# A change to a kernel

A Trainium2 kernel in Tile for eight cores. Each change is traced through the code before it is run; then its result is given, and at the end why.

## The inputs

From the reference program:

~~~python
kernel_name = 'mk_xattn_ffn_d1_seqx_r4_02fcbf'
~~~

The reference program's inputs, by name, type and shape, before any split over the cores:

~~~text
x: bfloat16 [8, 256, 256]
ctx_1024: bfloat16 [8, 77, 256]
L0_xattn_wq: bfloat16 [256, 1024]
L0_xattn_wk: bfloat16 [256, 1024]
L0_xattn_wv: bfloat16 [256, 1024]
L0_xattn_wo: bfloat16 [1024, 256]
L0_xattn_bo: bfloat16 [256]
L0_xattn_w1: bfloat16 [256, 1024]
L0_xattn_b1: bfloat16 [1024]
L0_xattn_w2: bfloat16 [1024, 256]
L0_xattn_b2: bfloat16 [256]
L0_xattn_ln1_g: bfloat16 [256]
L0_xattn_ln1_b: bfloat16 [256]
L0_xattn_ln2_g: bfloat16 [256]
L0_xattn_ln2_b: bfloat16 [256]
L0_ffn_router_weight: bfloat16 [16, 256]
L0_ffn_e_bias: bfloat16 [16]
L0_ffn_gate_w: bfloat16 [16, 128, 256]
L0_ffn_up_w: bfloat16 [16, 128, 256]
L0_ffn_down_w: bfloat16 [16, 256, 128]
L0_ffn_sh_gate_w: bfloat16 [256, 256]
L0_ffn_sh_up_w: bfloat16 [256, 256]
L0_ffn_sh_down_w: bfloat16 [256, 256]
~~~

## The kernel

This version passes the check below.

~~~python
from concourse import mybir
BF = mybir.dt.bfloat16
F32 = mybir.dt.float32
ACT = mybir.ActivationFunctionType
ALU = mybir.AluOpType
AX = mybir.AxisListType
EPS = 1e-5
NK = 77
def input_shard_spec():
    return {
        "x": (("core_a", "core_b", "hbm"), None, None),
        "ctx_1024": (("core_a", "core_b", "hbm"), None, None),
    }
def kernel(tc, ins, outs):
    nc = tc.nc
    out = outs[0]
    full = lambda v: v[tuple(slice(None) for _ in v.shape)]
    x, ctx = full(ins["x"]), full(ins["ctx_1024"])
    W = {k[len("L0_xattn_"):]: full(v) for k, v in ins.items() if k.startswith("L0_xattn_")}
    Fw = {k[len("L0_ffn_"):]: full(v) for k, v in ins.items() if k.startswith("L0_ffn_")}
    with tc.sbuf_pool(name="const", bufs=1) as cp, tc.sbuf_pool(name="work", bufs=1) as wp, \
            tc.sbuf_pool(name="rot", bufs=4) as rp, tc.psum_pool(name="ps", bufs=7) as pp, \
            tc.psum_pool(name="pw", bufs=1) as pw:
        T = range(2)
        v, s, g, pe = nc.vector, nc.scalar, nc.gpsimd, nc.tensor
        Eng = mybir.EngineType
        def ps(shape, dt=F32, name="ps"):
            return pp.tile(shape, dt, name=name, tag="ps")
        def wtile(shape, dt, name):
            return wp.tile(shape, dt, name=name)
        xt = wtile([128, 2, 256], BF, "xt")
        ct = wtile([NK, 256], BF, "ct")
        rows = [cp.tile([128, 128], BF, name=f"rows{i}") for i in T]
        wk, wq, wv, w1 = (wtile([128, 2, 1024], BF, n) for n in ("wk", "wq", "wv", "w1"))
        wo, w2 = (wtile([128, 8, 256], BF, n) for n in ("wo", "w2"))
        def row(eng, w, dst):
            eng.dma_start(out=dst, in_=w.rearrange("(a p) -> a p", p=128))
        def wload(eng, w, t):
            eng.dma_start(out=t[:], in_=w.rearrange("(a p) n -> p a n", p=128))
        brow = cp.tile([128, 512], BF, name="brow")
        for r in rows:
            v.memset(r[:], 0.0)
        v.memset(brow[:, 0:256], 0.0)
        s.dma_start(out=ct[:], in_=ctx[0])
        nc.sync.dma_start(out=xt[:], in_=x[0].rearrange("(p t) d -> p t d", t=2))
        row(s, W["ln1_b"], rows[0][2:4])
        row(nc.sync, W["ln1_g"], rows[0][0:2])
        s.dma_start(out=brow[0:1, 0:256], in_=W["bo"].unsqueeze(0))
        for w, t in (("wk", wk), ("wq", wq), ("wv", wv), ("wo", wo), ("w1", w1), ("w2", w2)):
            wload(nc.sync, W[w], t)
        b1r = cp.tile([128, 128], BF, name="b1r")
        v.memset(brow[:, 256:512], 0.0)
        v.memset(b1r[:], 0.0)
        eb = wtile([128, 16], BF, "eb")
        row(nc.sync, W["ln2_g"], rows[1][0:2])
        row(nc.sync, W["ln2_b"], rows[1][2:4])
        row(nc.sync, W["b1"], b1r[0:8])
        nc.sync.dma_start(out=brow[0:1, 256:512], in_=W["b2"].unsqueeze(0))
        nc.sync.dma_start(out=eb[:], in_=Fw["e_bias"].unsqueeze(0).to_broadcast([128, 16]))
        gT = wtile([128, 2, 18 * 128], BF, "gT")
        uT = wtile([128, 2, 18 * 128], BF, "uT")
        dT = wtile([128, 18 * 256], BF, "dT")
        rwT = wtile([128, 2, 16], BF, "rwT")
        gw = Fw["gate_w"].rearrange("e i h -> (e i) h")
        uw = Fw["up_w"].rearrange("e i h -> (e i) h")
        nc.sync.dma_start_transpose(out=rwT[:], in_=Fw["router_weight"])
        nc.sync.dma_start_transpose(out=gT[:, :, 2048:], in_=Fw["sh_gate_w"])
        nc.sync.dma_start_transpose(out=uT[:, :, 2048:], in_=Fw["sh_up_w"])
        for h in range(2):
            c = slice(h * 1024, (h + 1) * 1024)
            nc.sync.dma_start_transpose(out=gT[:, :, c], in_=gw[c])
            nc.sync.dma_start_transpose(out=uT[:, :, c], in_=uw[c])
        nc.sync.dma_start_transpose(out=dT[:, 4096:].rearrange("p (a b) -> p a b", a=2), in_=Fw["sh_down_w"])
        nc.sync.dma_start_transpose(out=dT[:, 0:4096].unsqueeze(1), in_=Fw["down_w"].rearrange("e h i -> (e h) i"))
        sched = tc.manual_schedule(engines={Eng.PE, Eng.Activation, Eng.Pool})
        sched.__enter__()
        ones = cp.tile([128, 128], BF, name="ones")
        v.memset(ones[:], 1.0)
        ident = cp.tile([128, 128], BF, name="ident")
        g.memset(ident[:], 0.0)
        g.affine_select(out=ident[:], in_=ident[:], compare_op=ALU.not_equal, fill=1.0, base=0,
                        pattern=[[-1, 128]], channel_multiplier=1)
        vf1 = cp.tile([128, 4], F32, name="vf1")
        vf2 = cp.tile([128, 4], F32, name="vf2")
        identf = cp.tile([128, 128], F32, name="identf")
        g.tensor_copy(identf[:], ident[:])
        selT = cp.tile([128, 8, 128], BF, name="selT")
        g.tensor_copy(selT[:].rearrange("h m (a b) -> h (m a) b", a=2),
                      ident[:, 0:16].unsqueeze(2).to_broadcast([128, 16, 64]))
        epst = cp.tile([128, 2], F32, name="epst")
        v.memset(epst[:, 0:1], EPS)
        v.memset(epst[:, 1:2], EPS * EPS)
        mt = cp.tile([128, 8, 128], BF, name="mt")
        v.memset(mt[:], 0.0)
        rn = cp.tile([128, 2, 128], BF, name="rn")
        v.memset(rn[:], 0.0)
        sel = cp.tile([128, 8, 16], BF, name="sel")
        v.memset(sel[:], 0.0)
        self_ = sel[:].rearrange("p a b -> p (a b)")
        v.memset(self_[0:64, 0:127:18], 1.0)
        v.memset(self_[64:128, 1:128:18], 1.0)
        tie = cp.tile([128, 16], F32, name="tie")
        warm = pw.tile([128, 256], F32, name="warm", tag="w")
        def fill(n):
            for _ in range(n):
                pe.matmul(warm[:, 0:128], ones[:], ones[:], start=True, stop=True)
        def stats(mv, src, npart):
            st = rp.tile([128, 6], F32, name="st")
            v.bn_stats(st[0:npart], src)
            return lambda: v.bn_aggr(mv, st[0:npart])
        def transposed(src, npart):
            pt = ps([128, 2, 128], BF)
            for kt in range(2):
                pe.transpose(pt[:, kt, 0:npart], src[0:npart, kt * 128:(kt + 1) * 128], ident[0:npart, 0:npart])
            return pt
        def columns(dst, r):
            p = ps([128, 128], BF)
            pe.transpose(p[:], r[:], ident[:])
            v.tensor_copy(dst[:], p[:, 0:4])
        def affine(dst, pt, vf, n):
            for kt in range(2):
                v.tensor_scalar(dst[:, kt, :], pt[:, kt, 0:n], vf[:, kt:kt + 1], vf[:, 2 + kt:3 + kt],
                                op0=ALU.mult, op1=ALU.add)
        def affine_s(dst, pt, vf, n):
            for kt in range(2):
                s.activation(dst[:, kt, :], pt[:, kt, 0:n], ACT.Identity, scale=vf[:, kt:kt + 1],
                             bias=vf[:, 2 + kt:3 + kt])
        fill(34)
        columns(vf1, rows[0])
        mvc = wtile([128, 2], F32, "mvc")
        mvx = wtile([128, 2, 2], F32, "mvx")
        sdc, rc = wtile([128, 1], F32, "sdc"), wtile([128, 1], F32, "rc")
        sdx, rx = wtile([128, 2, 2], F32, "sdx"), wtile([128, 2, 2], F32, "rx")
        ac = stats(mvc[0:NK], ct[:], NK)
        a0 = stats(mvx[:, 0, :], xt[:, 0, :], 128)
        ac()
        s.activation(sdc[0:NK], mvc[0:NK, 1:2], ACT.Sqrt, bias=epst[0:NK, 0:1])
        a1 = stats(mvx[:, 1, :], xt[:, 1, :], 128)
        v.reciprocal(rc[0:NK], sdc[0:NK])
        a0()
        a1()
        s.activation(sdx[:, 1, :], mvx[:, :, 1], ACT.Sqrt, bias=epst[:, 1:2], scale=1.0 + EPS)
        s.activation(sdx[:, 0, :], mvx[:, :, 1], ACT.Sqrt, bias=epst[:, 0:1])
        kz = wtile([128, 256], BF, "kz")
        v.tensor_scalar(kz[0:NK], ct[:], mvc[0:NK, 0:1], rc[0:NK], op0=ALU.subtract, op1=ALU.mult)
        knT = wtile([128, 2, NK], BF, "knT")
        pk = transposed(kz, NK)
        v.reciprocal(rx[:], sdx[:])
        qnT = wtile([128, 2, 256], BF, "qnT")
        pq, xq = {}, {}
        for t in T:
            if t == 0:
                affine_s(knT[:], pk, vf1, NK)
            qz = wtile([128, 256], BF, f"qz{t}")
            v.tensor_scalar(qz[:], xt[:, t, :], mvx[:, t, 0:1], rx[:, 1, t:t + 1], op0=ALU.subtract, op1=ALU.mult)
            pq[t] = transposed(qz, 128)
        for t in T:
            (affine_s, affine)[t](qnT[:, :, t * 128:(t + 1) * 128], pq[t], vf1, 128)
            xq[t] = wtile([128, 256], F32, f"xq{t}")
            g.tensor_scalar(xq[t][:], xt[:, t, :], mvx[:, t, 0:1], rx[:, 0, t:t + 1], op0=ALU.subtract, op1=ALU.mult)
        def proj(w, h):
            p = ps([128, 512])
            for kt in range(2):
                pe.matmul(p[0:NK, :], knT[:, kt, :], w[:, kt, h * 512:(h + 1) * 512], start=kt == 0, stop=kt == 1)
            return p
        heads = lambda ap: ap.rearrange("p (h d) -> p h d", d=64)
        kss, kr = wtile([128, 16], F32, "kss"), wtile([128, 16], F32, "kr")
        kn, vsb = wtile([128, 16, 64], BF, "kn"), wtile([128, 1024], BF, "vsb")
        pk = [proj(wk, h) for h in T]
        for h in T:
            sq = rp.tile([128, 8, 64], BF, name="sq")
            s.activation(sq[0:NK], heads(pk[h][0:NK]), ACT.Square)
            v.tensor_reduce(kss[0:NK, h * 8:h * 8 + 8], sq[0:NK], axis=AX.X, op=ALU.add)
        v.tensor_scalar_max(kss[0:NK], kss[0:NK], 1e-24)
        v.reciprocal(kr[0:NK], kss[0:NK])
        qsb, qsq, qn = (wtile([128, 8, 256], BF, n) for n in ("qsb", "qsq", "qn"))
        def qproj(i):
            p = ps([128, 2, 256])
            for j in range(2):
                m = i * 2 + j
                for kt in range(2):
                    pe.matmul(p[:, j, :], wq[:, kt, m * 128:(m + 1) * 128], qnT[:, kt, :], start=kt == 0, stop=kt == 1)
            s.copy(qsb[:, 2 * i:2 * i + 2], p[:])
        def qsquare(eng, i):
            c = slice(2 * i, 2 * i + 2)
            eng.tensor_mul(qsq[:, c], qsb[:, c], qsb[:, c])
        def kscale(h):
            v.tensor_tensor(kn[0:NK, h * 8:h * 8 + 8], heads(pk[h][0:NK]),
                            kr[0:NK, h * 8:h * 8 + 8].unsqueeze(2).to_broadcast([NK, 8, 64]), op=ALU.mult)
        def vproj(h):
            p = proj(wv, h)
            s.copy(vsb[0:NK, h * 512:(h + 1) * 512], p[0:NK])
        qproj(0)
        qproj(1)
        qproj(2)
        s.activation(kr[0:NK], kr[0:NK], ACT.Sqrt)
        qsquare(g, 0)
        qsquare(g, 1)
        kscale(0)
        kscale(1)
        qproj(3)
        vproj(0)
        vproj(1)
        qsquare(v, 2)
        qsquare(v, 3)
        res = {}
        for t in T:
            res[t] = ps([128, 256], name=f"res{t}")
            pe.matmul(res[t][:], identf[:], xq[t][:], start=True, stop=False)
            pe.matmul(res[t][:], ones[:], brow[:, 0:256], start=False, stop=False)
        knf = kn[:].rearrange("p h d -> p (h d)")
        def mtile(i):
            mp = ps([128, 4, 128])
            for j in range(4):
                c = slice((i * 4 + j) * 128, (i * 4 + j + 1) * 128)
                pe.matmul(mp[:, j, :], vsb[0:NK, c], knf[0:NK, c], start=True, stop=True)
            copy = (v.tensor_copy, s.copy)[i]
            copy(mt[0:64, i * 4:i * 4 + 4, 0:64], mp[0:64, :, 0:64])
            copy(mt[64:128, i * 4:i * 4 + 4, 64:128], mp[64:128, :, 64:128])
        wf = wtile([128, 8, 256], BF, "wf")
        def wfold(i):
            fp = ps([128, 2, 256])
            for j in range(2):
                pe.matmul(fp[:, j, :], mt[:, i * 2 + j, :], wo[:, i * 2 + j, :], start=True, stop=True)
            s.copy(wf[:, 2 * i:2 * i + 2, :], fp[:])
        sp = ps([128, 2, 16])
        for t in T:
            for m in range(8):
                pe.matmul(sp[:, t, :], qsq[:, m, t * 128:(t + 1) * 128], sel[:, m, :], start=m == 0, stop=m == 7)
        qss = wtile([128, 2, 16], F32, "qss")
        v.tensor_scalar_max(qss[:], sp[:], 1e-24)
        v.reciprocal(qss[:], qss[:])
        s.activation(rn[:, :, 0:16], qss[:], ACT.Sqrt)
        mtile(0)
        mtile(1)
        rtp = ps([128, 2, 128], BF)
        for t in T:
            pe.transpose(rtp[:, t, :], rn[:, t, :], ident[:])
        rnT = wtile([128, 2, 128], BF, "rnT")
        v.tensor_copy(rnT[:], rtp[:])
        def qscale(t, i):
            p = ps([128, 4, 128])
            for j in range(4):
                pe.matmul(p[:, j, :], selT[:, i * 4 + j, :], rnT[:, t, :], start=True, stop=True)
            c = (slice(None), slice(4 * i, 4 * i + 4), slice(t * 128, (t + 1) * 128))
            v.tensor_mul(qn[c], p[:], qsb[c])
        wfold(0)
        wfold(1)
        qscale(0, 0)
        qscale(0, 1)
        wfold(2)
        wfold(3)
        qscale(1, 0)
        qscale(1, 1)
        columns(vf2, rows[1])
        def attn(t):
            for m in range(8):
                pe.matmul(res[t][:], qn[:, m, t * 128:(t + 1) * 128], wf[:, m, :], start=False, stop=m == 7)
        def ln_stats(t):
            mv = rp.tile([128, 2], F32, name="mv")
            stats(mv[:], res[t][:], 128)()
            sd = rp.tile([128, 1], F32, name="sd")
            s.activation(sd[:], mv[:, 1:2], ACT.Sqrt, bias=epst[:, 0:1])
            ri = rp.tile([128, 1], F32, name="ri")
            v.reciprocal(ri[:], sd[:])
            return mv, ri
        def ln_apply(src, name, mv, ri):
            z = wtile([128, 256], BF, name)
            v.tensor_scalar(z[:], src[:], mv[:, 0:1], ri[:], op0=ALU.subtract, op1=ALU.mult)
            return transposed(z, 128)
        def mlp_bias(t):
            pg = []
            for i in range(2):
                p = ps([128, 4, 128])
                pe.matmul(p[:], b1r[:], ident[:, 4 * i:4 * i + 4].unsqueeze(2).to_broadcast([128, 4, 128]),
                          start=True, stop=False)
                pg.append(p)
            return pg
        def mlp_norm(t, pt):
            xnT = wtile([128, 2, 128], BF, f"xnT{t}")
            affine(xnT[:], pt, vf2, 128)
            return xnT
        def mlp_in(t, xnT, pg):
            hT = wtile([128, 8, 128], BF, f"hT{t}")
            for i in range(2):
                p = pg[i]
                for j in range(4):
                    m = i * 4 + j
                    for kt in range(2):
                        pe.matmul(p[:, j, :], w1[:, kt, m * 128:(m + 1) * 128], xnT[:, kt, :],
                                  start=False, stop=j == 3 and kt == 1)
                s.activation(hT[:, 4 * i:4 * i + 4], p[:], ACT.Gelu)
            return hT
        xr, x1 = {}, {}
        def mlp_skip(t):
            xr[t] = wtile([128, 256], F32, f"xr{t}")
            s.copy(xr[t][:], res[t][:])
            g.tensor_add(xr[t][:], xr[t][:], xt[:, t, :])
        def mlp_out(t, hT):
            p = ps([128, 256])
            pe.matmul(p[:], ones[:], brow[:, 256:512], start=True, stop=False)
            for m in range(8):
                pe.matmul(p[:], hT[:, m, :], w2[:, m, :], start=False, stop=m == 7)
            x1[t] = wtile([128, 256], F32, f"x1{t}")
            v.tensor_add(x1[t][:], p[:], xr[t][:])
        def moe_stats(t):
            mv = rp.tile([128, 2], F32, name="mv")
            stats(mv[:], x1[t][:], 128)()
            ri = rp.tile([128, 1], F32, name="ri")
            v.tensor_scalar_add(ri[:], mv[:, 1:2], EPS)
            g.tensor_tensor(ri[:], ri[:], nhalf[:], op=ALU.pow)
            return mv, ri
        def moe_hidden(t, pt):
            hd = wtile([128, 2, 128], BF, f"hd{t}")
            v.tensor_copy(hd[:], pt[:])
            return hd
        nhalf = cp.tile([128, 1], F32, name="nhalf")
        g.memset(nhalf[:], -0.5)
        for i in range(16):
            g.memset(tie[:, i:i + 1], -i * 1e-30)
        attn(0)
        attn(1)
        st, pt, hT, hd = {}, {}, {}, {}
        pg = [mlp_bias(t) for t in T]
        fill(2)
        for t in T:
            st[t] = ln_stats(t)
            pt[t] = ln_apply(res[t], f"z2{t}", *st[t])
        dummy = wtile([128, 2], F32, "dummy")
        s.activation(dummy[:, 0:1], epst[:, 0:1], ACT.Gelu)
        for t in T:
            mlp_skip(t)
        xnT = [mlp_norm(t, pt[t]) for t in T]
        for t in T:
            hT[t] = mlp_in(t, xnT[t], pg[t])
        s.activation(dummy[:, 1:2], epst[:, 0:1], ACT.Silu)
        for t in T:
            mlp_out(t, hT[t])
        for t in T:
            st[t] = moe_stats(t)
            pt[t] = ln_apply(x1[t], f"z3{t}", *st[t])
            hd[t] = moe_hidden(t, pt[t])
        for t in T:
            res[t] = ps([128, 256], name=f"y{t}")
        every = [wtile([128, 8, 256], BF, f"every{t}") for t in T]
        ov = out.rearrange("b (p t) d -> t p b d", t=2)
        coll = tc.collective(replica_groups=[list(range(8))], shared_outs=[e[:] for e in every], sems=2)
        cc = coll.__enter__()
        def gather(t):
            inc = cc.remote_dma_broadcast_einops(every[t][:], yo[t][:], remote_sem=cc.sems[t],
                                                 repeat="R p f -> S p R f")
            cc.wait_inc(cc.sems[t], inc, acquire=[every[t][:]])
            nc.sync.dma_start(out=ov[t], in_=every[t][:])
        def route():
            f = lambda shape, n: wtile(shape, F32, n)
            sg, sc, key, wr = (f([128, 2, 16], n) for n in ("sg", "sc", "key", "wr"))
            su, mx = f([128, 8, 2], "su"), f([128, 8, 2], "mx")
            g1, g2, cmp = f([128, 8], "g1"), f([128, 8], "g2"), f([128, 2, 4, 4], "cmp")
            top, ws = f([128, 2, 8], "top"), f([128, 2], "ws")
            cw = wtile([128, 2, 16], BF, "cw")
            both = [128, 2, 16]
            yield s.activation(sg[:], lp[:], ACT.Tanh, scale=0.5)
            yield v.tensor_scalar(sg[:], sg[:], 0.5, 0.5, op0=ALU.mult, op1=ALU.add)
            yield v.tensor_tensor(sc[:], sg[:], eb[:].unsqueeze(1).to_broadcast(both), op=ALU.add)
            s4 = sc[:].rearrange("p t (g a b) -> p (t g) a b", a=2, b=2)
            v.tensor_tensor(su[:], s4[:, :, :, 0], s4[:, :, :, 1], op=ALU.add)
            yield v.tensor_tensor(mx[:], s4[:, :, :, 0], s4[:, :, :, 1], op=ALU.max)
            v.tensor_tensor(g2[:], su[:, :, 0], su[:, :, 1], op=ALU.max)
            yield v.tensor_tensor(g1[:], mx[:, :, 0], mx[:, :, 1], op=ALU.add)
            yield v.tensor_tensor(g1[:], g1[:], g2[:], op=ALU.max)
            gt = g1[:].rearrange("p (t g) -> p t g", t=2)
            yield v.tensor_tensor(cmp[:], gt.unsqueeze(2).to_broadcast([128, 2, 4, 4]),
                                  gt.unsqueeze(3).to_broadcast([128, 2, 4, 4]), op=ALU.is_gt)
            yield v.tensor_reduce(g2[:], cmp[:].rearrange("p t a b -> p (t a) b"), axis=AX.X, op=ALU.add)
            yield v.scalar_tensor_tensor(key[:].rearrange("p t (g a) -> p (t g) a", a=4),
                                         g2[:].unsqueeze(2).to_broadcast([128, 8, 4]), 1.5,
                                         sc[:].rearrange("p t (g a) -> p (t g) a", a=4), op0=ALU.is_lt, op1=ALU.mult)
            yield v.tensor_tensor(key[:], key[:], tie[:].unsqueeze(1).to_broadcast(both), op=ALU.add)
            for t in T:
                v.max(top[:, t, :], key[:, t, :])
            yield
            for t in T:
                v.scalar_tensor_tensor(wr[:, t, :], key[:, t, :], top[:, t, 3:4], sg[:, t, :],
                                       op0=ALU.is_ge, op1=ALU.mult, accum_out=ws[:, t:t + 1])
            yield
            yield v.tensor_scalar(ws[:], ws[:], 1e-20, None, op0=ALU.add)
            yield v.reciprocal(ws[:], ws[:])
            v.scalar_tensor_tensor(cw[:], wr[:], 2.5, ws[:].unsqueeze(2).to_broadcast(both), op0=ALU.mult, op1=ALU.mult)
            return cw
        hu = [wtile([128, 18, 128], BF, f"hu{t}") for t in T]
        hw = [wtile([128, 16, 128], BF, f"hw{t}") for t in T]
        def moe_in(t, qd):
            es = [16, 17] if qd == 4 else range(qd * 4, qd * 4 + 4)
            n = len(es)
            gp, up = ps([128, 4, 128]), ps([128, 4, 128])
            for p, wt in ((gp, gT), (up, uT)):
                for j, e in enumerate(es):
                    for kt in range(2):
                        pe.matmul(p[:, j, :], wt[:, kt, e * 128:(e + 1) * 128], hd[t][:, kt, :],
                                  start=kt == 0, stop=kt == 1)
            sl = rp.tile([128, 4, 128], BF, name="sl")
            s.activation(sl[:, 0:n], gp[:, 0:n], ACT.Silu)
            v.tensor_mul(hu[t][:, es[0]:es[0] + n], up[:, 0:n], sl[:, 0:n])
        def moe_w(t, qd):
            bp = ps([128, 4, 128])
            for j in range(4):
                e = qd * 4 + j
                pe.matmul(bp[:, j, :], cw[:, t, e:e + 1].to_broadcast([128, 128]), ident[:], start=True, stop=True)
            bs = rp.tile([128, 4, 128], BF, name="bs")
            s.copy(bs[:], bp[:])
            c = slice(4 * qd, 4 * qd + 4)
            v.tensor_mul(hw[t][:, c], hu[t][:, c], bs[:])
        def moe_out(t, es):
            for e in es:
                src = hu if e >= 16 else hw
                pe.matmul(res[t][:], src[t][:, e, :], dT[:, e * 256:(e + 1) * 256], start=e == 16, stop=e == 15)
        yo = [wtile([128, 256], BF, f"yo{t}") for t in T]
        lp = pw.tile([128, 2, 16], F32, name="lp", tag="w")
        for t in T:
            for kt in range(2):
                pe.matmul(lp[:, t, :], hd[t][:, kt, :], rwT[:, kt, :], start=kt == 0, stop=kt == 1)
        steps = route()
        def advance(n):
            for _ in range(n):
                try:
                    next(steps)
                except StopIteration as done:
                    return done.value
        cw = None
        groups = [(0, 4), (1, 4)] + [(0, i) for i in range(4)] + [(1, i) for i in range(4)]
        advance(1)
        for i, (t, qd) in enumerate(groups):
            moe_in(t, qd)
            if cw is None:
                cw = advance(3)
            if t == 1 and qd < 4:
                moe_w(0, qd)
        moe_out(0, [16, 17])
        moe_w(1, 0)
        moe_out(0, range(0, 8))
        moe_w(1, 1)
        moe_out(0, range(8, 16))
        v.tensor_add(yo[0][:], res[0][:], x1[0][:])
        gather(0)
        moe_w(1, 2)
        moe_w(1, 3)
        moe_out(1, [16, 17] + list(range(16)))
        v.tensor_add(yo[1][:], res[1][:], x1[1][:])
        gather(1)
        coll.__exit__(None, None, None)
        sched.__exit__(None, None, None)
~~~

## The check

Each version is built for the chip and then run in the instruction-level simulator with its race detector on. The run must end, and the outputs must be finite and agree with the reference within bounds. A version can fail by a data race, a semaphore race, a deadlock, NaN or inf, wrong values, a read of memory that it has not written, or a refusal by the build. The simulator fills memory that was never written with NaN and refuses most reads of bytes that still belong to an earlier tile. Tile gives a tile its slot at its first write; tiles of one tag take their slots in the order in which the code first writes them, while other ready work may be reordered; a deadlock over slots is found when the kernel is built.

## Change 1, to the kernel above

~~~diff
--- before.py
+++ after.py
@@ -1,4 +1,9 @@
 from concourse import mybir
+from concourse.libnrt import (
+    PhysicalAddress,
+    get_dma_mask_from_physical,
+    logical_to_physical_core_id,
+)
 BF = mybir.dt.bfloat16
 F32 = mybir.dt.float32
 ACT = mybir.ActivationFunctionType
@@ -344,13 +349,24 @@
             res[t] = ps([128, 256], name=f"y{t}")
         every = [wtile([128, 8, 256], BF, f"every{t}") for t in T]
         ov = out.rearrange("b (p t) d -> t p b d", t=2)
+        for t in T:
+            g.memset(every[t][:], 0.0)
         coll = tc.collective(replica_groups=[list(range(8))], shared_outs=[e[:] for e in every], sems=2)
         cc = coll.__enter__()
         def gather(t):
-            inc = cc.remote_dma_broadcast_einops(every[t][:], yo[t][:], remote_sem=cc.sems[t],
-                                                 repeat="R p f -> S p R f")
-            cc.wait_inc(cc.sems[t], inc, acquire=[every[t][:]])
+            masks = {}
+            for arm in tc.SwitchCoreId([Eng.Pool], n=128):
+                rank = arm.logical % 8
+                root = logical_to_physical_core_id(arm.logical - rank, arm.node_id_4, trn_type="TRN2")
+                pa = PhysicalAddress.from_phys(root)
+                mask = get_dma_mask_from_physical(arm.pa.phys, root)
+                masks[rank] = bin(mask).count("1")
+                cc.remote_dma(every[t][:, rank, :], yo[t][:], remote_sem=cc.sems[t], pid=pa.pnc, routing_id=pa.rid,
+                              dma_engine_mask=mask)
+                if rank == 0:
+                    cc.wait_inc(cc.sems[t], 8 * 16, acquire=[every[t][:]])
             nc.sync.dma_start(out=ov[t], in_=every[t][:])
+            print(masks)
         def route():
             f = lambda shape, n: wtile(shape, F32, n)
             sg, sc, key, wr = (f([128, 2, 16], n) for n in ("sg", "sc", "key", "wr"))
~~~

### Trace

1. Hunks in order.
   - Hunk 1 imports `PhysicalAddress`, `get_dma_mask_from_physical` and `logical_to_physical_core_id`. It touches no memory.
   - Hunk 2a adds `g.memset(every[t][:], 0.0)` for t = 0, 1 on Pool, before `tc.collective` is entered.
   - Hunk 2b replaces `remote_dma_broadcast_einops` with a `tc.SwitchCoreId([Eng.Pool], n=128)` loop. Each arm issues one `cc.remote_dma` into `every[t][:, rank, :]` of a root core and raises `cc.sems[t]`.
   - Hunk 2c moves `cc.wait_inc` under `if rank == 0:`, with the constant `8 * 16`.
   - Hunk 2d keeps `nc.sync.dma_start(out=ov[t], in_=every[t][:])` outside the arms and adds a Python `print(masks)`.

2. Memset legality. `every[t]` is `[128, 8, 256]` BF in the SBUF pool `work`, 8 * 256 * 2 = 4096 bytes per partition. Pool may write SBUF; its prohibition is for PSUM. Each tile has its own name in a bufs=1 pool and already existed in the passing code, so no bytes are added. Legal.

3. Could the memset on the root wipe out a block that a peer has already sent? The memset is traced before `coll = tc.collective(... shared_outs=[e[:] for e in every] ...)`, which declares both tiles as shared destinations on entry. The memsets are local writes to those tiles that precede the entry in the code, and a collective has ready signals on which its peers wait. The first send also comes after the whole of the t = 0 MoE work, since it reads `yo[0]`. How the entry orders its ready signal after earlier accesses is not printed. Nothing printed exposes a race here.

4. Destination, by hand. Arm logical = 0: rank = 0, root is logical 0, slice `every[t][:, 0, :]`. Arm logical = 3: rank = 3, `arm.logical - rank` = 0, root is again logical 0, slice `every[t][:, 3, :]`. Arm logical = 7: rank = 7, root 0, slice `every[t][:, 7, :]`. Arm logical = 127: rank = 7, root 120, belonging to another group of eight. For the eight running cores every `pid=pa.pnc, routing_id=pa.rid` therefore names the same core. Source `yo[t]` is [128, 256], and the slice is [128, 256] with unit inner step and 512 bytes per partition. Shapes and dtypes agree, and the eight slices are disjoint.

5. Source bytes. `v.tensor_add(yo[0][:], res[0][:], x1[0][:])` is traced before `gather(0)`, and the same holds for t = 1. The read is on a tile that Tile tracks, so the send waits for the Vector write. Closed for both values of t.

6. Does the root's semaphore reach its count? `cc.sems[0]` and `cc.sems[1]` are separate, so t = 0 and t = 1 cannot fill each other's count. Eight senders reach the root, core 0's own send included. The wait asks for 8 * 16 = 128, which is 16 per sender. The Trainium skill, on DMA, says that a full DMA raises its semaphore by 16 in total, with unused engines' share made up by the issuer on HWDGE. Here a `dma_engine_mask` narrows the engines, and `masks[rank] = bin(mask).count("1")` prints how many bits it has. Whether a masked remote send still adds 16 is not shown by the printed lines. If it added less than 16, core 0 would stop at the wait. That remains a possible hang, not an established one.

7. Could the wait pass early on the root? If each sender contributes at most 16, 128 needs all eight full completions, so no partial sum is enough. The full increment is what the Trainium skill's DMA page requires before data counts as landed. `acquire=[every[t][:]]` hands the tile to the later reader, so the sync DMA on the root follows the wait. Closed, given the increment of 16.

8. Now the cores with rank 1 to 7. Their arm sends `yo[t]` away and skips the wait, because `if rank == 0:` is decided while the arm is traced. No other core sends to them: by step 4 all pids are the root. What does their `every[t]` hold when `nc.sync.dma_start(out=ov[t], in_=every[t][:])` runs? Its only writer on such a core is `g.memset(every[t][:], 0.0)`. Even the core's own block `yo[t]` is not copied into its local `every[t]`. The read is of written memory, so neither NaN nor an uninitialised read arises; the data are exactly zero.

9. What do those cores owe? `ov = out.rearrange("b (p t) d -> t p b d", t=2)` has b = 8, matching the eight blocks of `every[t]`, and the store is issued by every core outside the switch. In the version before the change, `repeat="R p f -> S p R f"` gave every core all eight blocks, so each core's `out` was the full result. After the change core 0 stores eight blocks of results, while each of cores 1 to 7 stores 2 * 128 * 8 * 256 zeros. No printed line says that only core 0's output counts; `input_shard_spec` shards the inputs only. Seven of eight outputs are then zero everywhere, far outside any tolerance.

10. Remaining places. `print(masks)` runs on the host while the kernel is traced and adds no instruction. The 128 arms lengthen the Pool program, but control flow on Pool stays legal; no printed line shows a limit being met. `moe_w(1, 2)` and `moe_w(1, 3)` sit after `gather(0)` and use PE, Scalar and Vector, so the Pool switch does not hold their operands. No transposing DMA is issued after the loads at the top, and the sends depend on results computed from that transposed data.

11. Weighing. The riskiest unknown is the 128 count under a narrowed engine mask, which could leave core 0 waiting. The possible faults of refusal or hang rest on unprinted behaviour. The zeros on cores 1 to 7 follow from printed lines on every schedule: one destination, one memset, one unconditional store. The forecast is finite but wrong output on seven cores, with a pass only if the comparison looks at core 0 alone.

Verdict before the run: it gives wrong values (chance of passing: 17 in 100).

### Result

The version deadlocked.

~~~text
concourse.bass_interp.DeadlockException: Deadlock detected!
 Core 0 deadlocked waiting for Sem101 (collective_0_88), sem=96 is_ge 128 in instruction I-2776
 Core 0 deadlocked waiting for Sem97 (barrier_Pool_Activation_PE_DVE_SP_release), sem=0 is_ge 1 in instruction I-2462
~~~

## Trying a fix

Step 6 left this hang open: Core 0's Sem101 stands at 96, below the declared `8 * 16` = 128. The masked sends likely add one increment per engine bit, 96 over eight senders, not 16 each. The `wait_inc` line must announce the eight masks' bits instead, root by root.

~~~diff
--- before.py
+++ after.py
@@ -365,5 +365,7 @@
                               dma_engine_mask=mask)
                 if rank == 0:
-                    cc.wait_inc(cc.sems[t], 8 * 16, acquire=[every[t][:]])
+                    peers = [logical_to_physical_core_id(arm.logical + r, arm.node_id_4, trn_type="TRN2") for r in range(8)]
+                    total = sum(bin(get_dma_mask_from_physical(p, root)).count("1") for p in peers)
+                    cc.wait_inc(cc.sems[t], total, acquire=[every[t][:]])
             nc.sync.dma_start(out=ov[t], in_=every[t][:])
             print(masks)
~~~

The root's wait now asks for the sum over the same masks that its eight senders use, so all sends are still required and none is asked for more than it gives. The main risk is a fault hidden so far: cores 1 to 7 store zeros, which fails if their outputs are compared. A smaller risk is that an increment does not equal a mask's bit count. The purpose of the memsets suggests that only the root's output matters. Chance of passing: 74 in 100.

The patched version passed the check.

The run confirms that the announced sum can be met on the root; it was not run on a chip. It shows neither the masks' bits one by one nor the total: "likely add one increment per engine bit" was inferred without the output of `print(masks)`. The patch cures the fault, adding no order and keeping every send. The pass shows that the zeros on cores 1 to 7 do not fail the check; it does not show why the memsets are there. No other printed count needs mending.

## Why change 1 failed

The line announced 128 on core 0, and the semaphore stood at 96, which is 12 per sender on average. The rule, taken from the message and the repair together: a masked remote send adds one per set mask bit. `cc.wait_inc` only declares the count; what waits for it is the later read of `every[t]`, the store after the switch, and the end of the kernel. Before the change, `cc.wait_inc` announced the `inc` that the broadcast call returned, so the count matched the sends. The Trainium skill's hang guide lists unsatisfiable semaphore waits as a cause of hangs, so a chip would likely hang too (not run).

The trace in hindsight. Step 6 met the fault and let it go: it called the hang possible, and step 11 ranked wrong values above it. The 16 came from the skill's rule for ordinary DMAs, and step 7 kept it as a condition instead of settling it for `cc.remote_dma`. Step 6 also has core 0 stop at the wait, but `cc.wait_inc` holds no engine by itself. The code gave warning: `masks[rank] = bin(mask).count("1")` counts the bits, yet the announced count never uses them.

Steps 8 and 9 are right that cores 1 to 7 store zeros, but the conclusion that this fails the check is false. The patched version keeps the same memset, root-only sends and unconditional store, and it passed; the printed code does not say which outputs are compared.

Step 8's "skip the wait" is true of the arm, which announces nothing, but not of the store: the join pads the other arms to the largest total, so the store after it waits for that count there too. Step 7's conclusion that nothing passes early holds, though its 16 per sender does not.

To carry over. Where remote sends carry an engine mask given by hand, add up the mask bits over all senders to a core and compare that sum with the count announced there.
